# A change to a kernel

A Trainium2 kernel in raw Bass. Each change is traced through the code before it is run; then its result is given, and at the end why.

## The inputs

From the reference program:

~~~python
kernel_name = 'mk_gnn_preln_d1_gnn_r32_a49891'
_drawn_inputs = setup_inputs
def setup_inputs(seed: int=0):
    np.random.seed(seed)
    _w = jnp.asarray
    def _rec_inputs():
        import jax
        import jax.numpy as jnp
        _gk = jax.random.key(seed)
        x = -0.0006008 + 1.001 * jax.random.normal(jax.random.fold_in(_gk, 1), (3125, 256), jnp.float32)
        src = jax.random.randint(jax.random.fold_in(_gk, 2), (50000,), 0, 3125, jnp.int32)
        dst = jnp.minimum((3125 * jax.random.uniform(jax.random.fold_in(_gk, 3), (50000,)) ** 2.0).astype(jnp.int32), 99999)
        _o = jnp.argsort(dst, stable=True)
        src = src[_o]
        dst = dst[_o]
        return (x, src, dst)
    x, src, dst = _rec_inputs()
    def _L0_gnn_setup():
        import jax, jax.numpy as jnp
        import numpy as np
        N_NODES = 10000
        N_EDGES = 10000
        IN_CH = 256
        LATENT = 128
        OUT_CH = 256
        def _glorot(key, fan_in, fan_out):
            s = jnp.sqrt(2.0 / (fan_in + fan_out)).astype(jnp.float32)
            return jax.random.normal(key, (fan_in, fan_out), dtype=jnp.float32) * s
        def _sage_conv(x, src, dst, Wl, Wr, b):
            n = x.shape[0]
            agg = jax.ops.segment_sum(x[src], dst, num_segments=n)
            deg = jax.ops.segment_sum(jnp.ones_like(dst, dtype=x.dtype), dst, num_segments=n)
            mean = agg / jnp.maximum(deg, 1.0)[:, None]
            return mean @ Wl + x @ Wr + b
        key = jax.random.key(seed)
        ks = jax.random.split(key, 16)
        x = jax.random.normal(ks[0], (N_NODES, IN_CH), dtype=jnp.float32)
        edge_index = jax.random.randint(ks[1], (2, N_EDGES), 0, N_NODES, dtype=jnp.int64)
        dims = [(IN_CH, 2 * LATENT), (2 * LATENT, LATENT), (LATENT, 2 * LATENT), (2 * LATENT, OUT_CH)]
        params = {}
        for i, (fi, fo) in enumerate(dims, start=1):
            params[f'Wl{i}'] = _glorot(ks[2 + 3 * (i - 1)], fi, fo)
            params[f'Wr{i}'] = _glorot(ks[3 + 3 * (i - 1)], fi, fo)
            params[f'b{i}'] = jnp.zeros((fo,), dtype=jnp.float32)
        return {'x': x, 'edge_index': edge_index, **params}
    _L0_gnn_all = _L0_gnn_setup()
    _L0_gnn_in = {k: v for k, v in _L0_gnn_all.items() if k in ('Wl1', 'Wr1', 'b1', 'Wl2', 'Wr2', 'b2', 'Wl3', 'Wr3', 'b3', 'Wl4', 'Wr4', 'b4')}
    del _L0_gnn_all
    return {'x': x, 'src': src, 'dst': dst, 'L0_gnn_Wl1': _L0_gnn_in['Wl1'], 'L0_gnn_Wr1': _L0_gnn_in['Wr1'], 'L0_gnn_b1': _L0_gnn_in['b1'], 'L0_gnn_Wl2': _L0_gnn_in['Wl2'], 'L0_gnn_Wr2': _L0_gnn_in['Wr2'], 'L0_gnn_b2': _L0_gnn_in['b2'], 'L0_gnn_Wl3': _L0_gnn_in['Wl3'], 'L0_gnn_Wr3': _L0_gnn_in['Wr3'], 'L0_gnn_b3': _L0_gnn_in['b3'], 'L0_gnn_Wl4': _L0_gnn_in['Wl4'], 'L0_gnn_Wr4': _L0_gnn_in['Wr4'], 'L0_gnn_b4': _L0_gnn_in['b4']}
def setup_inputs(seed=0):
    import zlib
    import numpy as np
    out = dict(_drawn_inputs(seed))
    spreads = {'L0_gnn_b1': (0.0, 0.1),
     'L0_gnn_b2': (0.0, 0.1),
     'L0_gnn_b3': (0.0, 0.1),
     'L0_gnn_b4': (0.0, 0.1)}
    factors = {}
    for name, (base, spread) in spreads.items():
        noise = np.random.default_rng([zlib.crc32(name.encode()), seed]).standard_normal(out[name].shape)
        drawn = base * np.exp(spread * noise) if base else spread * noise
        out[name] = jnp.asarray(drawn.astype(out[name].dtype))
    for name, factor in factors.items():
        out[name] = (out[name] * factor).astype(out[name].dtype)
    return out
~~~

## The kernel

This version passes the check below. Parts that the changes do not touch are left out, as marked.

~~~python
import concourse.bass as bass
from concourse import mybir
from contextlib import ExitStack, contextmanager
class Order:
    def __init__(self, engine, semaphore):
        self.engine, self.semaphore, self.count, self.before = engine, semaphore, 0, 0
    def after(self, instruction):
        instruction.then_inc(self.semaphore, 1)
        self.count += 1
        self.engine.wait_ge(self.semaphore, self.before + self.count)
    @contextmanager
    def rounds(self, done_rounds, per_round, n_rounds):
        start = self.count
        self.before, self.count = done_rounds * per_round + start, 0
        yield
        assert self.count == per_round, (self.count, per_round)
        self.before, self.count = 0, start + per_round * n_rounds
def sage_stack_kernel(nc, x, src, dst, Wl1, Wr1, b1, Wl2, Wr2, b2, Wl3, Wr3, b3, Wl4, Wr4, b4, out):
    f32, f16, bf16, i32 = mybir.dt.float32, mybir.dt.float16, mybir.dt.bfloat16, mybir.dt.int32
    ALU, ACT, AX = mybir.AluOpType, mybir.ActivationFunctionType, mybir.AxisListType
    P = 128
# ... lines 22 to 24 left out
    NT = -(-N // P)
# ... lines 26 to 29 left out
    NCH = NFULL + 1
    assert NFULL * TPC == NT - 1 and 0 < TAIL <= P
# ... lines 32 to 39 left out
    assert RP <= P and 96 <= RWIDE
    ET = -(-E // P)
    WIN = 8
    PAIRS = -(-N // (2 * WIN))
    NWIN = 2 * PAIRS
    WPC = CH // WIN
    WTAIL = NWIN - NFULL * WPC
    KEYS = WIN * NT
    NPAD = NWIN * WIN
    PAD_DST = 4095
    SRC_MID, DST_MID = 1562, 1563
    BLOCKS = -(-N // WIN)
    BATCH = 4
# ... lines 53 to 55 left out
    WINDOWS = ([(4 * i, 4) for i in range(THIN)]
               + [(WIN * i, WIN) for i in range(THIN_BLOCKS, BLOCKS)])
    NW_ = len(WINDOWS)
    STEPS = ([16, 7, 6, 5, 5] + [4] * 4 + [3] * 14 + [2] * 127 + [1] * NW_)[:NW_]
    PAIR_WINDOWS = [[] for _ in range(PAIRS)]
    for w_, (d0_, _) in enumerate(WINDOWS):
        PAIR_WINDOWS[d0_ // (2 * WIN)].append(w_)
# ... lines 63 to 67 left out
    def steps_of(pairs):
        return sum(STEPS[w] for pair in pairs for w in PAIR_WINDOWS[pair])
    def cost_of(pairs):
        return sum(STEPS[w] * (P + NT * WINDOWS[w][1]) for pair in pairs for w in PAIR_WINDOWS[pair])
    ORDER = [NFULL - 1, NFULL] + list(range(NFULL - 2, -1, -1))
    assert NCH % 2 == 1 and NCH >= 5
    DUE = {-1: ORDER[0:1], 0: ORDER[1:3], **{q: [ORDER[q + 1]] for q in range(2, NCH - 2)}}
    FILLS = {q: [w for c in DUE.get(q, []) for w in pairs_of(c)] for q in range(-1, NCH)}
    spread = pairs_of(ORDER[-1])
    even = sum(cost_of(FILLS[q] + spread * (q == 2)) for q in range(2, NCH)) / (NCH - 3)
    for q in range(2, NCH - 2):
        more = []
        while cost_of(FILLS[q] + more + spread[-1:]) <= even:
            more.insert(0, spread.pop())
        FILLS[q] += more
    FILLS[NCH - 2] = spread
    DUE[NCH - 2] = [ORDER[-1]]
    FILL = [w for q in range(-1, NCH) for w in FILLS[q]]
    FILL_AT = {w: i for i, w in enumerate(FILL)}
    HOT_AT = {w: steps_of(FILL[:FILL_AT[w]]) for w in FILL}
    NSTEPS = sum(STEPS)
    NSTEPS += NSTEPS % 2
# ... lines 90 to 105 stand in the diff
    PIECES = [(0, FIRST), (FIRST, NEXT), (NEXT, middle), (middle, len(STEP))]
    LATE_N = max(b - a for a, b in PIECES[2:]) + 1 & -2
    LATE_TILES = -(-LATE_N // P)
    LAST_ROW = RP * RG - 1
    CUT, MID = window_at(ORDER[0] * WPC), window_at(ORDER[2] * WPC)
    MID_BLOCK = ORDER[2] * WPC
    assert FIRST <= 64 and NEXT - FIRST <= 128 and LATE_N <= 400
    assert BOUNDS - CUT <= 80 and CUT - MID <= 112 and MID <= 512 and MID_BLOCK < THIN_BLOCKS
    assert KEYS <= 256 and P <= KEYS
    RUNS = []
    for at_, (w, i) in enumerate(STEP):
        if i:
            continue
        k = STEPS[w]
        piece = next(j for j, (a, b) in enumerate(PIECES) if a <= at_ < b)
        assert at_ + k <= PIECES[piece][1]
        r = RUNS[-1] if RUNS else None
        if r and r[2] == k and r[0] + r[1] == w and r[4] == piece and WINDOWS[r[0]][1] == WINDOWS[w][1]:
            r[1] += 1
        else:
            RUNS.append([w, 1, k, at_, piece])
    AHEAD = 2
    BY_STEPS = 3
    CUT_SLOT = 2 * CH
    STEP_AT = {w: at for at, (w, i) in enumerate(STEP) if i == 0}
    def edge_cuts(c):
        sums, parts, slot, at = [], [], 0, 0
        for pair in pairs_of(c):
            for w in PAIR_WINDOWS[pair]:
                (d0, wide), k, first = WINDOWS[w], STEPS[w], STEP_AT[w]
                size = k * (wide + 1)
                if at + size > CUT_SLOT:
                    slot, at = slot + 1, 0
                p = parts[-1] if parts else None
                joined = p and p[0] + p[1] == first and p[2] == slot and p[4] == wide
                if joined:
                    p[1] += k
                else:
                    parts.append([first, k, slot, at, wide])
                r = sums[-1] if sums else None
                if joined and r[4:] == [k, wide]:
                    r[3] += 1
                else:
                    sums.append([d0 - c * CH, slot, at, 1, k, wide])
                at += size
        assert slot < 2
        return sums, parts
    FOURS = []
    for w, k in enumerate(STEPS[:MID]):
# ... lines 155 to 157 left out
    assert all(k == 1 for k in STEPS[MID:])
# ... lines 159 to 161 left out
    assert TAIL <= TWIN and TWIN + TAIL <= P
    STACK = TWIN + TAIL
    BEFORE = [sum(min(TPC, NT - c * TPC) for c in ORDER[:j]) for j in range(NCH + 1)]
    def script(q):
        steps = [("step", (w, i)) for w in FILLS[q] for i in range(steps_of([w]))]
# ... lines 167 to 176 left out
        slots = [1 if kind in ("sum", "half") else LIN_SLOTS * (q != 2) for kind, _ in work]
        first, last = 0, len(work) - 2 * AHEAD
        if q == 0:
            first, last = 2 * FIRST_STEPS_K, len(work)
        events, taken = [], 0
        for i, item in enumerate(work):
            events.append(item)
            upto = max(0, min(len(steps), -(-len(steps) * sum(slots[first:i + 1]) // sum(slots[first:last]))))
            events += steps[taken:upto]
            taken = upto
        assert taken == len(steps)
        return events + [("summed", NT - 1)]
    def filled_after(q):
        return sum(len(FILLS[p]) for p in range(-1, q + 1))
    def hots_after(q):
        return steps_of(FILL[:filled_after(q)])
    FIRST_STEPS_K = 5
    LIN_K, NARROW_K, TURN_K = 2, 10, 18
    FIRST_LIN_K, FIRST_NARROW_K = (2, 5), 13
    LIN_SLOTS = 2
    TUSED = RP * (REACH // P)
    TCOLS = TUSED + 2 * BATCH
    H0_SCALE = 2048.0
    FP16_ROOM = 32768.0
    EPS = 1e-5
    ctx = ExitStack()
    with ctx:
        def sb(name, shape, dt):
            return ctx.enter_context(nc.sbuf_tensor(name, shape, dt))
        def pb(name, shape, dt):
            return ctx.enter_context(nc.psum_tensor(name, shape, dt))
        def sem(name):
# ... lines 209 to 224 stand in the diff
        minus_one = sb("minus_one", [P, 2], f16)
        plan_all = sb("plan", [P, 2 * NWIN], i32)
        plan = plan_all[0:1, :].rearrange("p (w a) -> p w a", a=2)
        W3 = plan_all[:, 0:2 * D].bitcast(f32).rearrange("p (a n) -> p a n", a=2)
        b4rows = plan_all[:, 2 * D:3 * D].bitcast(f32)
        heavy = sb("heavy", [1, NCH], i32)
        W14 = sb("W14", [P, 2, 2, D], f32)
        Wl2_sb = sb("Wl2_sb", [P, 2, F2], f32)
        aggT = sb("aggT", [P, 2, CH], f32)
        selfT = sb("selfT", [P, 2, CH], f32)
        newT = sb("newT", [P, 2, CH], f32)
        partsT = sb("partsT", [P, 2, CH], f16)
        newH = sb("newH", [P, TPC, 2, D], f16)
        rdeg = sb("rdeg", [P, CH], f32)
        ident16 = sb("ident16", [P, P], f16)
        columns = sb("columns", [P, 12], f32)
        bT = columns[:, 0:5]
        scale = columns[:, 5:8]
        unscale = columns[:, 8:12]
        upper = newH[:, TPC // 2:TPC, :, :].rearrange("p t h f -> p (t h f)")
# ... lines 245 to 252 left out
        def region(first, last, rows_):
            return taker([[k, first // 2, last // 2] for k in rows_])
        def taker(room):
            def take(*shape):
                size = 1
                for n in shape:
                    size *= n
                r = next(r for r in room if r[1] + size <= r[2])
                at = counts[:, r[0], :].bitcast(f32)[:, r[1]:r[1] + size]
                r[1] += size
# ... lines 263 to 274 left out
        assert WR2 + max(HALF, (NT - IN_EARLY) * 2 * D) <= early.shape[-1] and HALF + IN_EARLY * 2 * D <= NT * 2 * D
# ... lines 276 to 301 left out
        def row(k, at, n):
            return counts[:, k, at:at + n]
# ... lines 304 to 319 left out
        below_high = counts[:, 0:RG, early_cols:early_cols + BOUNDS - CUT]
        chosen_first = counts[:, 0:RG, early_cols + 80:early_cols + 80 + FIRST]
        below_mid = counts[:, 0:RG, early_cols + 144:early_cols + 144 + CUT - MID]
        NEXT_EVEN = NEXT - FIRST + 1 & -2
        chosen_next = counts[:, 0:RG, early_cols + 256:early_cols + 256 + NEXT_EVEN]
# ... lines 325 to 336 left out
        step_four = halves(nook, 2 * (max(STEPS) // 2 + 1))
# ... lines 338 to 340 left out
        W3s = [lasting(D) for _ in range(2)]
        Wr2s = lasting(2, F2)
        ones32 = lasting(P)
        bias_rows = [lasting(D) for _ in range(3)]
        heavy_f = nook(NCH)
        stats = nook(TPC, 6)
        moments = [nook(TPC, 2) for _ in range(NCH)]
        spare = nook(D // 2).bitcast(f16)
        eps = nook(1)
        wsq1 = [lasting(2, D) for _ in range(2)]
        wsq2 = [lasting(2, F2) for _ in range(2)]
        wsq3 = [lasting(D) for _ in range(2)]
        norm1 = [lasting(D) for _ in range(2)]
        norm2 = [lasting(F2) for _ in range(2)]
        norm3 = [lasting(D) for _ in range(2)]
# ... lines 356 to 360 left out
        window_ps = pb("window_ps", [P, 2, 512], f32)
# ... lines 362 to 410 left out
        cuts_made = sem("cuts_made")
# ... lines 412 to 425 left out
        hot_made = sem("hot_made")
# ... lines 427 to 453 left out
        H_stored = sem("H_stored")
# ... lines 455 to 491 left out
        def over_places(eng, do, first, places=NCH):
            do(1, 1 - first)
            do(2, first)
            with eng.Fori(1, (places - 1) // 2) as i:
                do(2 * i + 1, 1 - first)
                do(2 * i + 2, first)
# ... lines 498 to 503 left out
        assert len(FILLS[-1]) == 32
# ... lines 505 to 514 left out
        def cuts_of(part):
            first, n, slot, at, wide = part
            return cuts[slot][:, at:at + n * (wide + 1)].rearrange("p (s d) -> p s d", d=wide + 1)
        def wait_h0T(eng, *places):
            for j in places or range(NCH):
                eng.wait_ge(h0T_stored[j], 16)
        def h0_ps(j):
            if j < 3:
                return lin_ps[:, 0, :], lin_ps[:, 1, :]
            return (degree_ps, turn_bank) if j % 2 else (window_ps[:, 0, :], window_ps[:, 1, :])
# ... lines 525 to 549 left out
        def _(sp):
# ... lines 551 to 582 left out
            for i, b in enumerate((b1, b2, b3)):
                small(bias_rows[i][:, 0:b.shape[0]],
                      b.rearrange("(o n) -> o n", o=1).broadcast_to([P, b.shape[0]]))
            assert nw == NW
# ... lines 587 to 592 left out
            for l in (1, 2, 3, 4):
# ... lines 594 to 600 left out
                def double_tail(q):
                    n = size_of(chunk_at(q))[0]
                    sp.wait_ge(chunk_begun, q + 1)
                    sp.dma_start(counts[TWIN:TWIN + TAIL, NT - 1, chunk_cols(chunk_at(q), n)],
                                 counts[0:TAIL, NT - 1, chunk_cols(chunk_at(q), n)]).then_inc(tail_doubled, 16)
                def load_rdeg(q, l=l):
                    c = chunk_at(q)
                    n, t = size_of(c)
                    sp.dma_start(rdeg[:, 0:n], rdeg_d[0:1, chunk_cols(c, n)].broadcast_to([P, n])
# ... lines 610 to 653 left out
                def first_loads(l):
                    sp.wait_ge(hT_stored[l - 1], 16 * (NCH - 1))
                    load_self(0, l)
                    if l == 2:
                        sp.wait_ge(rdeg_stored, 16 * BY_STEPS)
                        sp.wait_ge(rdeg_row_stored, 16 * (NCH - BY_STEPS))
# ... lines 660 to 662 left out
                def after(q, last=False):
                    if l == 1 and not last:
                        double_tail(q + 1)
                    if last and l == 4:
                        for i in range(TPC):
                            sp.wait_ge(rows_made[i], 1)
                            c = ORDER[-1]
                            sp.dma_start(out[c * CH + i * P:c * CH + (i + 1) * P, :],
                                         newT[:, :, :].rearrange("p a b -> p (a b)")[:, i * D:(i + 1) * D]
                                         ).then_inc(last_stored, 16)
                        return
                    sp.wait_ge(lin_done[l], both(q + 1, LIN[l], 1 if l == 4 else LIN[l]))
                    if last and l < 4:
                        first_loads(l + 1)
                    if not last:
                        load_self(q + 1)
                        if l > 1:
                            sp.wait_ge(agg_scaled[l], AGG[l] * (q + 1))
                            load_rdeg(q + 1)
                    if l == 1 and isinstance(q, int) and q == 0:
                        for j in range(3, NCH):
# ... lines 684 to 689 stand in the diff
                        store_new(q)
                        if l == 1 and BY_STEPS <= q + 1 < NCH:
                            store_rdeg_row(q + 1)
                        if l == 1 and not last:
                            store_H(q)
                    else:
                        store_out(q)
                        if not last:
                            load_x4(q + 1)
                if l == 1:
                    double_tail(0)
                    for j in range(3):
                        store_h0T(j)
                    load_self(0)
                else:
                    sp.wait_ge(hT_stored[l - 1], 16 * NCH)
                if l == 2:
                    for i, w in enumerate((Wl3, Wr3)):
                        sp.dma_start(W3[:, i, :], w).then_inc(late_loaded, 16)
                    sp.dma_start(b4rows, b4.rearrange("(o n) -> o n", o=1).broadcast_to([P, D])
# ... lines 710 to 717 left out
                if l == 1:
                    for q in range(2, NCH - 2):
                        after(q)
                    sp.wait_ge(degree_inverted, BY_STEPS)
                    for q in range(BY_STEPS):
# ... lines 723 to 734 left out
        def _(pool):
# ... lines 736 to 749 left out
            numbers(cut_at[:, :], [[NT, WIN + 2]])
            fill(minus_one[:, :], -1.0)
            numbers(bound_high, [[WIN, BOUNDS - CUT]], base=WIN * WPC * ORDER[0] - DST_MID)
# ... lines 753 to 755 left out
            numbers(bound_mid[:, THIN - MID:], [[WIN, CUT - THIN]], base=4 * THIN - DST_MID)
            fill(eps, EPS / H0_SCALE ** 2)
            assert made == CONSTS_RANK
            def step_keys(of, n, k, w):
                d0, wide = WINDOWS[w]
                numbers(of, [[-NT * wide, n], [0, k]], base=NT * (DST_MID - d0))
            numbers(number_twice, [[1, RG], [0, 2]], rows=RG)
            numbers(step_four, [[SPAN, step_four.shape[-1]]])
            numbers(numbers_to, [[1, KEYS]])
# ... lines 765 to 768 left out
            assert made == CONSTS_NEXT
# ... lines 770 to 774 left out
            assert made == CONSTS_TURN
            fill(edge_key[:, TUSED:], float(NT * PAD_DST))
            fill(edge_src[:, TUSED:], 0.0)
# ... lines 778 to 786 left out
            assert made == CONSTS, (made, CONSTS)
            fill(ones32, 1.0)
            g = nc.gpsimd
            for w, n, k, at, piece in RUNS:
                if piece > 1:
                    d0, wide = WINDOWS[w]
                    at -= PIECES[piece][0]
                    g.iota(win_key_late[piece - 2][:, at:at + n * k], pattern=[[-NT * wide, n], [0, k]],
# ... lines 795 to 804 left out
                for j in range(LATE_TILES):
                    n = min(P, b - a - j * P)
                    at = i * LATE_TILES + j
                    g.indirect_dma_start(gathered_rows[i][j][0:n, :], None, rows_d[:, :],
                                         bass.IndirectOffsetOnAxis(first_row[0:n, at:at + 1], 0)
                                         ).then_inc(rows_gathered[i], 16)
            for q in range(BY_STEPS, NCH):
                pool.wait_ge(agg_scaled[1], 2 * q)
                if q > BY_STEPS:
                    pool.wait_ge(rdeg_row_stored, 16 * (q - BY_STEPS))
                g.memset(rdeg[:, :], 0.0).then_inc(rdeg_cleared, 1)
            pool.wait_ge(late_loaded, LATE)
            def bias_x(q):
                n, t = size_of(chunk_at(q))
                pool.wait_ge(x4_loaded, 16 * (q + 1))
                for i in range(t):
                    q = P if n == CH else n
                    nc.gpsimd.tensor_tensor(x4[0:q, i, :], x4[0:q, i, :], b4rows[0:q, :], ALU.add
                                            ).then_inc(x4_biased, 1)
            bias_x(0)
# ... lines 825 to 832 stand in the diff
        def load_heavy(eng, regs, part):
            chunks = slice(ORDER[2], NCH) if part == 0 else slice(0, ORDER[2])
            eng.wait_ge(plan_made, 3 * part + 3)
            eng.load(regs[1][chunks], heavy[0:1, chunks])
        def heavy_windows(eng, c, regs, do):
            n_heavy = eng.snap(regs[1][c], min_val=0, max_val=WPC)
            with eng.If(n_heavy > 0):
                with eng.Fori(0, n_heavy) as i:
                    w = (c * WPC + i).with_bounds(min_val=0, max_val=NWIN - 1)
                    eng.load(regs[0], plan[0:1, bass.ds(w, 1), :])
                    do(w, eng.snap(regs[0][0], min_val=0, max_val=ET - 1),
                       eng.snap(regs[0][1], min_val=1, max_val=ET // BATCH + 1))
        @block.vector
        def _(dve):
            order = Order(dve, dve_order)
            v = nc.vector
            v.memset(x_in[NFULL][:, 0, :], 0.0).then_inc(tail_cleared, 1)
            def row_starts(n):
                return dst_rows[0:RP, 0:REACH].rearrange("p (g e) -> p g e", e=FINE)[:, :, 0:n]
            def bcast_pairs(table, n):
                return table[0:RP, :, :].unsqueeze(2).broadcast_to([RP, RG, n // 2, 2])
            def bcast_groups(row, n):
                return row.rearrange("p (n d) -> p n d", d=2).unsqueeze(1).broadcast_to([RP, RG, n // 2, 2])
            dve.wait_ge(dst_loaded, 16 * EDGE_DMAS)
            v.tensor_single_scalar(first_twice[0:RP, :, :], row_starts(1).broadcast_to([RP, RG, 2]), -float(DST_MID),
                                   ALU.add).then_inc(rows_found, 1)
            v.tensor_single_scalar(row_first[0:RP, :].unsqueeze(2), row_starts(1), -float(DST_MID), ALU.add
# ... lines 860 to 905 left out
            def bases(of, into, first):
                for w, n, k, at, piece in RUNS:
                    if piece == of:
                        cols = slice(at - first, at - first + n * k)
                        ins = v.tensor_tensor(into[0:RP, cols].rearrange("p (n k) -> p n k", k=k),
                                              lo[0:RP, w:w + n].unsqueeze(2).broadcast_to([RP, n, k]),
                                              step_four[0:RP, 0:k].unsqueeze(1).broadcast_to([RP, n, k]), ALU.add)
                order.after(ins)
            def choose_early(piece, picks, n):
# ... lines 915 to 920 left out
                v.tensor_tensor(picks[0:RP, :, :].rearrange("p g (n d) -> p g n d", d=2),
                                bcast_groups(base_early[0:RP, at:at + n], n), bcast_pairs(number_twice, n),
                                ALU.is_equal).then_inc(steps_chosen, 1)
# ... lines 924 to 933 left out
            def twice(row, n):
                return row.unsqueeze(2).broadcast_to([P, n, 2])
# ... lines 936 to 939 left out
            def step_keys(turn, piece, win_key, key, tile):
# ... lines 941 to 945 left out
                v.tensor_tensor(step_key[:, a:b, :], twice(key[:, 0:n], n), twice(tile[:, 0:n], n), ALU.add
                                ).then_inc(step_tables, 1)
            def early_tables(piece):
# ... lines 949 to 954 left out
                v.tensor_copy(step_src[:, a:b, :], twice(within_i[:, 0:n], n))
                step_keys(piece, piece, step_win_key[:, a:b], key_part, tile_i)
                dve.wait_ge(step_tables, piece + 1)
            def edge_tables():
                dve.wait_ge(src_whole, 1)
                cut_sources(whole[1], within_i, tile_i, TUSED)
                v.tensor_copy(edge_src[:, 0:TUSED], within_i[:, 0:TUSED])
                v.scalar_tensor_tensor(out=edge_key[:, 0:TUSED], in0=table_ps(2, TUSED)[1], scalar=float(NT),
# ... lines 963 to 981 left out
            def plan_rounds(first, rounds, at, n):
                order.after(v.tensor_single_scalar(first[0:1, :], first[0:1, :], SPAN.bit_length() - 1,
                                                   ALU.logical_shift_right))
                v.tensor_copy(plan[0:1, at:at + n, 0], first[0:1, 0:n]).then_inc(plan_made, 1)
                order.after(v.tensor_tensor(rounds[0:1, :], first[0:1, 1:n + 1], first[0:1, 0:n], ALU.subtract))
                order.after(v.tensor_single_scalar(rounds[0:1, :], rounds[0:1, :], float(BATCH), ALU.add))
                v.tensor_single_scalar(plan[0:1, at:at + n, 1], rounds[0:1, :], BATCH.bit_length() - 1,
# ... lines 989 to 1054 left out
                order.after(v.tensor_reduce(out=tops[:, 2:3], in_=bound, axis=AX.X, op=ALU.max))
                order.after(v.tensor_scalar(tops, tops, 1e-30, 1.0 / FP16_ROOM, ALU.max, ALU.mult))
                order.after(v.reciprocal(tops, tops))
                order.after(v.tensor_single_scalar(scale[:, :].bitcast(i32), tops.bitcast(i32), 0x7F800000,
                                                   ALU.bitwise_and))
                v.reciprocal(unscale[:, 1:4], scale[:, :]).then_inc(scales_made, 1)
            choose_early(0, chosen_first, FIRST)
            choose_early(1, chosen_next, NEXT_EVEN)
            h0_moments(0)
            early_tables(0)
            regs = heavy_registers(dve, "dve")
            batches = dve.alloc_register("dve_batches")
            keys_made = dve.alloc_register("dve_keys")
            noted = dve.alloc_register("dve_noted")
            dve.reg_mov(batches, 0)
            dve.reg_mov(keys_made, 0)
            dve.reg_mov(noted, 0)
            def step(w, i):
                at = HOT_AT[w] + i
                group = GROUP_OF[at]
# ... lines 1075 to 1087 stand in the diff
                last.then_inc(hot_made, 1)
            def heavy_of(q):
                if not DUE.get(q):
                    return
                done = hots_after(q)
                dve.wait_ge(hot_used, done)
                def rounds(w, first, n):
                    dve.wait_ge(batch_used, dve.snap(batches, min_val=0, max_val=NWIN * ET) + 1)
                    v.tensor_scalar(heavy_key, win_number[:, bass.ds(w, 1)], -float(KEYS), float(NT * DST_MID),
                                    ALU.mult, ALU.add).then_inc(heavy_key_made, 1)
                    dve.reg_add(keys_made, keys_made, 1)
                    with dve.Fori(0, n) as r:
                        made = dve.snap(batches, min_val=0, max_val=NWIN * ET) + 1
                        keys = dve.snap(keys_made, min_val=1, max_val=NWIN)
                        tile = (first + BATCH * r).with_bounds(min_val=0, max_val=TCOLS - BATCH)
                        dve.wait_ge(heavy_key_made, keys)
                        dve.wait_ge(batch_used, made)
                        v.tensor_tensor(heavy_src,
                                        numbers_to[:, 0:P].unsqueeze(1).broadcast_to([P, BATCH, P]),
                                        edge_src[:, bass.ds(tile, BATCH)].unsqueeze(2).broadcast_to(
                                            [P, BATCH, P]), ALU.is_equal)
                        for j in range(BATCH):
                            last = v.tensor_scalar(heavy_keys[:, j, :], numbers_to,
                                                   edge_key[:, bass.ds(tile + j, 1)], heavy_key, ALU.subtract,
                                                   ALU.is_equal)
                        last.then_inc(batch_made, 1)
                        dve.reg_add(batches, batches, 1)
                def note(c, w):
                    dve.wait_ge(rdeg_cleared, ORDER.index(c) + 1 - BY_STEPS)
                    dve.reg_add(noted, noted, 1)
                    dve.wait_ge(heavy_summed, dve.snap(noted, min_val=1, max_val=NWIN))
                    v.tensor_reduce(out=rdeg[:, bass.ds((w - c * WPC).with_bounds(min_val=0, max_val=WPC - 1) * WIN, WIN)],
                                    in_=degree_ps[:, 0:KEYS].rearrange("p (t w) -> p w t", w=WIN), axis=AX.X,
                                    op=ALU.add).then_inc(heavy_noted, 1)
                for c in DUE[q]:
                    if ORDER.index(c) < BY_STEPS:
                        heavy_windows(dve, c, regs, rounds)
                    else:
                        heavy_windows(dve, c, regs, lambda w, first, n: (rounds(w, first, n), note(c, w)))
                dve.wait_ge(batch_used, dve.snap(batches, min_val=0, max_val=NWIN * ET) + 1)
                if q + 1 >= BY_STEPS:
                    dve.wait_ge(heavy_noted, dve.snap(noted, min_val=0, max_val=NWIN) + 1)
            def cut_steps(q):
# ... lines 1131 to 1134 left out
                for part in parts:
                    first, n, _, _, wide = part
                    ins = v.tensor_tensor(cuts_of(part),
                                          step_key[:, first:first + n, 0:1].broadcast_to([P, n, wide + 1]),
                                          cut_at[:, 0:wide + 1].unsqueeze(1).broadcast_to([P, n, wide + 1]), ALU.is_ge)
                ins.then_inc(cuts_made, 1)
            def take_degrees(q):
                dve.wait_ge(cuts_summed, q - BY_STEPS + 1)
                dve.wait_ge(rdeg_cleared, q - BY_STEPS + 1)
                v.scalar_tensor_tensor(out=rdeg[:, :], in0=degree_ps[:, :], scalar=1.0, in1=rdeg[:, :], op0=ALU.max, op1=ALU.max
                                       ).then_inc(degrees_taken, 1)
            def invert_degrees(q, part):
                cols = slice(part * P, (part + 1) * P)
                dve.wait_ge(degrees_taken, q - BY_STEPS + 1)
                ins = v.reciprocal(rdeg[:, cols], rdeg[:, cols])
                if part == TPC - 1:
                    ins.then_inc(rdeg_made, 1)
            def scale_agg(l, q, bank):
# ... lines 1153 to 1159 left out
                for h in range(AGG[l]):
                    dve.wait_ge(agg_done[l], AGG[l] * q + h + 1)
                    v.scalar_tensor_tensor(out=aggT[:, h, 0:n], in0=(agg_ps, window_ps)[bank][:, h, 0:n],
# ... lines 1163 to 1196 left out
            for i, w in enumerate(FILLS[-1]):
                if i in between:
                    between[i]()
                for j in range(steps_of([w])):
# ... lines 1201 to 1211 left out
            for q in range(NCH):
                for kind, k in script(q):
# ... lines 1214 to 1218 left out
                        continue
                    if q == 0 and k in first_round:
                        first_round[k]()
                    if 1 <= q < BY_STEPS and k == DEGREE_K:
                        degrees(q)
                    if BY_STEPS <= q + 1 < NCH - 1 and k == CUT_AHEAD_K:
                        cut_steps(q + 1)
                    if q == NCH - 1 and k == CUT_K:
                        cut_steps(q)
                    if q >= BY_STEPS and k == TAKE_K + 3 * (q == NCH - 1):
                        take_degrees(q)
                    if q >= BY_STEPS and k - 3 * (q == NCH - 1) in INVERT_K:
                        invert_degrees(q, INVERT_K.index(k - 3 * (q == NCH - 1)))
                    if q == 1 and k in second_round:
                        second_round[k]()
                    if q >= 2 and k == LOW_K:
                        low_part(1, q - 1, 0)
                    if q >= 2 and k == COPY_K:
                        copy_turned(1, q - 1, 0)
                if q == 1:
# ... lines 1239 to 1244 stand in the diff
            def add_out(q):
                n, t = size_of(chunk_at(q))
                dve.wait_ge(x4_biased, both(q + 1, TPC, 1))
                if not isinstance(q, int) or q > 0:
                    dve.wait_ge(out_stored, 16 * q)
                else:
                    dve.wait_ge(hT_stored[3], 16 * NCH)
                rows_ = P if n == CH else n
                o = newT[:, :, :].rearrange("p a b -> p (a b)").rearrange("p (t f) -> p t f", t=TPC)
                for g, (at, k) in enumerate(((0, 2), (2, 2)) if n == CH else ((0, 1),)):
                    dve.wait_ge(lin_done[4], both(q, 2, 1) + g + 1)
                    v.tensor_tensor(o[0:rows_, at:at + k, :],
                                    lin_ps[0:rows_, g, 0:k * D].rearrange("p (t f) -> p t f", t=k),
                                    x4[0:rows_, at:at + k, :], ALU.add).then_inc(out_made, 1)
            for l in (2, 3, 4):
                def place(q, bank):
                    n, t = size_of(chunk_at(q))
                    scale_agg(l, q, bank)
                    if l == 2:
# ... lines 1264 to 1282 left out
            def scale_half(bank, g):
                cols = slice(g * HALF_CH, (g + 1) * HALF_CH)
                for h in range(2):
                    dve.wait_ge(agg_done[4], 2 * (NCH - 1) + 2 * g + h + 1)
                    v.scalar_tensor_tensor(out=aggT[:, h, cols], in0=(agg_ps, window_ps)[bank][:, h, cols],
# ... lines 1288 to 1304 left out
        def _(act):
# ... lines 1306 to 1360 left out
            def step(w, i):
                if i < steps_of([w]) - 1:
                    return
                act.wait_ge(hot_used, HOT_AT[w] + steps_of([w]))
                a.activation(counts[:, :, 2 * w * WIN:2 * (w + 1) * WIN].rearrange("p t (a w) -> p a t w", a=2),
                             window_ps[:, FILL_AT[w] % 2, 0:2 * KEYS].rearrange("p (a w t) -> p a t w", a=2, w=WIN),
# ... lines 1367 to 1370 left out
            def heavy_of(q):
                def store(w, first, n):
                    act.wait_ge(heavy_counted, act.snap(done_heavy, min_val=0, max_val=NWIN) + 1)
                    a.activation(counts[:, :, bass.ds(w * WIN, WIN)],
                                 window_ps[:, 0, 0:KEYS].rearrange("p (w t) -> p t w", w=WIN),
# ... lines 1376 to 1402 left out
            def high_part(l, q, h):
# ... lines 1404 to 1406 left out
                if l == 1:
                    act.wait_ge(narrow_done, q + 1)
                    if q + 1 >= BY_STEPS and q + 1 < NCH:
                        act.wait_ge(cuts_summed, q + 2 - BY_STEPS)
# ... lines 1411 to 1422 left out
            def spread_sources(piece):
                p0, p1 = PIECES[piece]
                act.wait_ge(within_cut, piece + 2)
                a.activation(step_src[:, p0:p1, :], within_late[:, 0:p1 - p0].unsqueeze(2).broadcast_to(
                    [P, p1 - p0, 2]), ACT.Copy).then_inc(step_sources, 1)
            def first_rows(part, cols, ps):
                act.wait_ge(rank_summed, part)
# ... lines 1430 to 1439 left out
            for i, w in enumerate(FILLS[-1]):
                step(w, steps_of([w]) - 1)
# ... lines 1442 to 1467 left out
            for q in range(NCH):
# ... lines 1469 to 1471 left out
                for kind, k in script(q):
# ... lines 1473 to 1482 left out
                    if k == DEGREE_COPY_K and q < BY_STEPS:
# ... lines 1484 to 1499 left out
        def _(pe):
# ... lines 1501 to 1505 left out
            def select_rows(turn, picks, n, at=0):
                for rows_, ps in zip((src16, dst16), table_ps(turn, n)):
# ... lines 1508 to 1520 left out
            def turn_rows(turn, piece):
                a, b = PIECES[piece]
                pe.wait_ge(rows_gathered[piece - 2], 16 * LATE_TILES)
                for at, ps in zip((P, 0), table_ps(turn, b - a)):
# ... lines 1525 to 1529 left out
            def select_edges():
                for rows_, ps in zip((src16, dst16), table_ps(2, TUSED)):
# ... lines 1532 to 1561 left out
                pe.wait_ge(consts_made, CONSTS + 1)
                if i == 1:
                    pe.wait_ge(degree_inverted, 1)
                for j in range(2):
                    for k in range(halves):
                        last = m(square_ps(i)[:, j * width:(j + 1) * width], ones32,
                                 sq[j][:, k, :] if halves == 2 else sq[j], start=(k == 0), stop=(k == halves - 1))
                last.then_inc(squares_summed, 1)
            def open_window(bank):
                m(window_ps[:, bank, 2 * KEYS:2 * KEYS + 2], ones16[:, :], ones16[:, 0:2], start=True, stop=False)
            def close_window(bank, done):
                m(window_ps[:, bank, 2 * KEYS:2 * KEYS + 2], ones16[:, :], ones16[:, 0:2], start=False,
                  stop=True).then_inc(done, 1)
            def step(pair, i):
                at, k = FILL_AT[pair], HOT_AT[pair] + i
                if i == 0 and at >= 2:
                    pe.wait_ge(window_stored, at - 1)
                w, j = STEP[k]
                group = GROUP_OF[k]
                first, n, wide = HOTS[group]
# ... lines 1582 to 1589 stand in the diff
            done_heavy = pe.alloc_register("pe_heavy")
            noted = pe.alloc_register("pe_noted")
            pe.reg_mov(batches, 0)
            pe.reg_mov(done_heavy, 0)
            pe.reg_mov(noted, 0)
            pe.sem_inc(batch_used, 1)
            pe.sem_inc(heavy_stored, 1)
            pe.sem_inc(heavy_noted, 1)
            def heavy_of(q):
                if not DUE.get(q):
                    return
                pe.wait_ge(window_stored, filled_after(q))
                def add(w, first, n):
                    pe.wait_ge(heavy_stored, pe.snap(done_heavy, min_val=0, max_val=NWIN) + 1)
                    open_window(0)
                    with pe.Fori(0, n):
                        pe.wait_ge(batch_made, pe.snap(batches, min_val=0, max_val=NWIN * ET) + 1)
                        for j in range(BATCH):
                            last = m(window_ps[:, 0, 0:KEYS], heavy_src[:, j, :], heavy_keys[:, j, :], start=False,
                                     stop=False)
# ... lines 1610 to 1613 left out
                def count(c, w):
                    place = ORDER.index(c)
                    pe.wait_ge(heavy_stored, pe.snap(done_heavy, min_val=0, max_val=NWIN) + 1)
                    if place == BY_STEPS:
                        pe.wait_ge(rdeg_made, BY_STEPS)
                    else:
                        pe.wait_ge(degrees_taken, place - BY_STEPS)
                    pe.wait_ge(heavy_noted, pe.snap(noted, min_val=0, max_val=NWIN) + 1)
                    m(degree_ps[:, 0:KEYS], ones16[:, :], counts[:, :, bass.ds(w * WIN, WIN)], start=True, stop=True
                      ).then_inc(heavy_summed, 1)
                    pe.reg_add(noted, noted, 1)
                for c in DUE[q]:
                    if ORDER.index(c) < BY_STEPS:
                        heavy_windows(pe, c, regs, add)
                    else:
                        heavy_windows(pe, c, regs, lambda w, first, n: (add(w, first, n), count(c, w)))
                pe.wait_ge(heavy_stored, pe.snap(done_heavy, min_val=0, max_val=NWIN) + 1)
                if q + 1 >= BY_STEPS:
# ... lines 1632 to 1689 left out
            def turn(l, q, h):
# ... lines 1691 to 1694 left out
                if n == CH:
                    for i in range(t):
                        for part in range(2):
                            last = nc.tensor.transpose(turn_ps[:, 2 * i + part, :],
                                                       partsT[:, part, i * P:(i + 1) * P], ident16[:, :])
# ... lines 1700 to 1702 left out
            def add_half(bank, k, g):
# ... lines 1704 to 1707 left out
                for h in range(2):
                    for part in range(parts):
                        last = m((agg_ps, window_ps)[bank][:, h, cols], tile[:, part, h * P:(h + 1) * P],
                                 counts[0:rows_, k, c * CH + g * HALF_CH:c * CH + (g + 1) * HALF_CH],
                                 start=k == 0 and part == 0, stop=k == NT - 1)
# ... lines 1713 to 1718 left out
            def add_sources(l, q, bank, k, first, final, halves=None):
# ... lines 1720 to 1727 left out
                for h in halves or range(AGG[l]):
                    for part in range(parts):
                        last = m((agg_ps, window_ps)[bank][:, h, 0:n], tile[:, part, h * P:(h + 1) * P],
                                 counts[0:rows_, k, chunk_cols(c, n)], start=first and part == 0,
                                 stop=final and part == parts - 1)
                        if l == 1 and first and h == 0 and part == 0:
# ... lines 1734 to 1736 left out
            def add_degrees(q):
# ... lines 1738 to 1746 left out
                for i in range(t):
                    for k in range(NT):
                        of = slice(0, TAIL if k == NT - 1 else P)
                        last = m(lin_ps[0:rows_, 0, 2 * i:2 * i + 2], counts[of, k, bass.ds((c * TPC + i) * P, rows_)],
                                 ones16[of, 0:2], start=(k == 0), stop=(k == NT - 1))
                last.then_inc(degree_done, 1)
            def sum_cuts(q):
                pe.wait_ge(cuts_made, q - BY_STEPS + 1)
                if q == BY_STEPS:
                    pe.wait_ge(rdeg_made, BY_STEPS)
                else:
                    pe.wait_ge(degrees_taken, q - BY_STEPS)
                for col, slot, at, n, k, wide in edge_cuts(ORDER[q])[0]:
                    size = wide + 1
                    of = cuts[slot][:, at:at + n * k * size].rearrange("p (n k d) -> p n k d", k=k, d=size)
                    for i in range(k):
                        for j, one in enumerate((ones16[:, :], minus_one[:, 0:1].broadcast_to([P, P]))):
                            last = m(degree_ps[:, col:col + n * wide], one, of[:, :, i, j:j + wide],
                                     start=(i == 0 and j == 0), stop=(i == k - 1 and j == 1))
                last.then_inc(cuts_summed, 1)
            def turn_degrees(q):
# ... lines 1768 to 1772 left out
                for i in range(t):
                    last = m(degree_ps[:, i * P:i * P + rows_], rdeg_columns[0:rows_, q, i:i + 1].broadcast_to([rows_, P]),
                             ident32[0:rows_, 0:rows_], start=True, stop=True)
                last.then_inc(degree_turned, 1)
            for i, w in enumerate(FILLS[-1]):
# ... lines 1778 to 1781 left out
                if i == len(FILLS[-1]) - 2:
                    load_heavy(pe, regs, 0)
                for j in range(steps_of([w])):
                    step(w, j)
            heavy_of(-1)
            for q in range(NCH):
# ... lines 1788 to 1791 left out
                if q < BY_STEPS:
# ... lines 1793 to 1797 left out
                for kind, k in script(q):
# ... lines 1799 to 1810 left out
                    if k == 1 and 0 < q < BY_STEPS:
# ... lines 1812 to 1858 left out
            for l in (2, 3, 4):
# ... lines 1860 to 1873 left out
                left = [do for _, dos in sorted(rest(l - 1, NCH - 1).items()) for do in dos]
# ... lines 1875 to 1929 left out
~~~

## The check

Each version is built for the chip and then run in the instruction-level simulator with its race detector on. The run must end, and the outputs must be finite and agree with the reference within bounds. A version can fail by a data race, a semaphore race, a deadlock, NaN or inf, wrong values, a read of memory that it has not written, or a refusal by the build. The simulator fills memory that was never written with NaN and refuses most reads of bytes that still belong to an earlier tile. The race detector takes semaphore waits and drains, with what follows from them, as order. Queue order serves between TensorE's matmuls and transposes, except in the row-tile case below; on another engine it does not order a compute instruction's write after an earlier compute instruction's read, whatever the distance. It also counts as data races, when nothing orders them, two engines on one PSUM bank and 32-partition quadrant, reads included; two matmuls from different row tiles of one tiling mode into one bank and quadrant; and two Pool instructions in which different Q7 cores both read or both write the same 16 partitions, the cores being counted from each operand's start partition. A wait on an engine's compute instruction covers its earlier compute instructions. Most reads of SBUF or PSUM bytes last written under another tensor's name are refused, padding included.

## Change 1, to the kernel above

~~~diff
--- before.py
+++ after.py
@@ -90,16 +90,23 @@
     STEP = [(w, i) for pair in FILL for w in PAIR_WINDOWS[pair] for i in range(STEPS[w])]
     RINGS = {WIN: 3, WIN // 2: 4}
     GROUPS = 3
+    SPREAD = 8
+    SPREAD_COLS = 2 * P
+    SPREAD_FROM = steps_of([w for q in range(-1, 2) for w in FILLS[q]])
+    SPREAD_TO = steps_of([w for q in range(-1, NCH - 2) for w in FILLS[q]])
+    assert all(2 * WIN * w >= SPREAD_COLS for q in range(2, NCH - 2) for w in FILLS[q])
+    assert GROUPS * SPREAD <= NT and NT * WIN // 2 <= P
     HOTS, GROUP_OF = [], {}
     ends = {steps_of([w for q in range(-1, p) for w in FILLS[q]]) for p in range(0, NCH + 1)}
     for at_, (w, _) in enumerate(STEP):
         wide = WINDOWS[w][1]
-        if at_ in ends or not HOTS or HOTS[-1][2] != wide or HOTS[-1][1] == RINGS[wide]:
+        room = SPREAD if SPREAD_FROM <= at_ < SPREAD_TO else RINGS[wide]
+        if at_ in ends or not HOTS or HOTS[-1][2] != wide or HOTS[-1][1] == room:
             HOTS.append([at_, 0, wide])
         HOTS[-1][1] += 1
         GROUP_OF[at_] = len(HOTS) - 1
-    SRC_SLOT = max(n * P for n in RINGS.values())
-    KEY_SLOT = max(n * NT * w for w, n in RINGS.items())
+    assert all(wide < WIN for at_, _, wide in HOTS if SPREAD_FROM <= at_ < SPREAD_TO)
+    HOT_SLOT = max(n * (P + (NT * w if w == WIN else P)) for w, n in RINGS.items())
     FIRST = steps_of(FILLS[-1])
     NEXT = FIRST + steps_of(FILLS[0])
     middle = next(at for at, (w, i) in enumerate(STEP) if i == 0 and 2 * at >= NEXT + len(STEP))
@@ -209,16 +216,26 @@
             return ctx.enter_context(nc.semaphore(name))
         counts = sb("counts", [P, NT, NPAD], f16)
         H = sb("H", [P, NT, 2, D], f16)
-        sizes = [GROUPS * SRC_SLOT, GROUPS * KEY_SLOT, KEYS, TCOLS, 2 * NSTEPS, 2 * TCOLS, 2 * NSTEPS]
+        sizes = [GROUPS * HOT_SLOT, KEYS, TCOLS, 2 * TCOLS, 4 * NSTEPS]
         early = sb("early", [P, sum(sizes)], f16)
         place = [sum(sizes[:i]) for i in range(len(sizes) + 1)]
         part = [early[:, place[i]:place[i + 1]] for i in range(len(sizes))]
-        hot_src = part[0].rearrange("p (g n) -> p g n", g=GROUPS)
-        hot_key = part[1].rearrange("p (g n) -> p g n", g=GROUPS)
-        numbers_to = part[2].bitcast(bf16)
-        edge_src = part[3].bitcast(bf16)
-        step_src, step_key = (part[i].bitcast(bf16).rearrange("p (s d) -> p s d", d=2) for i in (4, 6))
-        edge_key = part[5].bitcast(f32)
+        hots = part[0].rearrange("p (g n) -> p g n", g=GROUPS)
+        numbers_to = part[1].bitcast(bf16)
+        edge_src = part[2].bitcast(bf16)
+        edge_key = part[3].bitcast(f32)
+        step_both = part[4].bitcast(bf16).rearrange("p (s a d) -> p s a d", a=2, d=2)
+        step_src, step_key = (step_both[:, :, i, :] for i in range(2))
+        def hots_of(group):
+            first, n, wide = HOTS[group]
+            if SPREAD_FROM <= first < SPREAD_TO:
+                k = group % GROUPS * SPREAD
+                return counts[:, k:k + n, 0:2 * P].rearrange("p r (a k) -> p r a k", a=2)
+            return hots[:, group % GROUPS, 0:n * 2 * P].rearrange("p (r a k) -> p r a k", r=n, a=2)
+        def wide_hots_of(group):
+            n = HOTS[group][1]
+            at = hots[:, group % GROUPS, :]
+            return at[:, 0:n * P], at[:, n * P:n * (P + KEYS)]
         WR2 = 2 * 2 * F2
         Wr2_sb = early[:, 0:WR2].bitcast(f32).rearrange("p (k n) -> p k n", k=2)
         cut_at = sb("cut_at", [P, WIN + 2], bf16)
@@ -684,6 +701,7 @@
                             store_h0T(j)
                     if l == 1 and isinstance(q, int) and q == NCH - 2:
                         sp.wait_ge(H_stored, 16 * (NCH - 2))
+                        sp.wait_ge(cuts_made, NCH - BY_STEPS)
                         for j in range(NCH - 2):
                             load_H(j)
                     if l < 4:
@@ -825,8 +843,8 @@
             bias_x(1)
             with pool.Fori(2, NCH) as q:
                 bias_x(q)
-        heavy_src = hot_src[:, 0, 0:BATCH * P].rearrange("p (r n) -> p r n", r=BATCH)
-        heavy_keys = part[1][:, 0:BATCH * KEYS].rearrange("p (r n) -> p r n", r=BATCH)
+        heavy_src = part[0][:, 0:BATCH * P].rearrange("p (r n) -> p r n", r=BATCH)
+        heavy_keys = part[0][:, BATCH * P:BATCH * (P + KEYS)].rearrange("p (r n) -> p r n", r=BATCH)
         def heavy_registers(eng, name):
             return ([eng.alloc_register(f"{name}_plan{i}") for i in range(2)],
                     [eng.alloc_register(f"{name}_heavy{c}") for c in range(NCH)])
@@ -1075,13 +1093,20 @@
                 first, n, wide = HOTS[group]
                 if at > first:
                     return
-                keys = NT * wide
                 if group >= GROUPS:
                     before, m, _ = HOTS[group - GROUPS]
                     dve.wait_ge(hot_used, before + m)
-                for hot, table, size in ((hot_src, step_src, P), (hot_key, step_key, keys)):
+                if wide < WIN:
+                    pairs = numbers_to[:, 0:P].rearrange("p (n d) -> p n d", d=2)
+                    v.tensor_tensor(
+                        hots_of(group).rearrange("p r a (n d) -> p r a n d", d=2),
+                        pairs.unsqueeze(1).unsqueeze(1).broadcast_to([P, n, 2, P // 2, 2]),
+                        step_both[:, at:at + n, :, :].unsqueeze(3).broadcast_to([P, n, 2, P // 2, 2]),
+                        ALU.is_equal).then_inc(hot_made, 1)
+                    return
+                for hot, table, size in zip(wide_hots_of(group), (step_src, step_key), (P, KEYS)):
                     last = v.tensor_tensor(
-                        hot[:, group % GROUPS, 0:n * size].rearrange("p (r n d) -> p r n d", r=n, d=2),
+                        hot.rearrange("p (r n d) -> p r n d", r=n, d=2),
                         numbers_to[:, 0:size].rearrange("p (n d) -> p n d", d=2).unsqueeze(1).broadcast_to(
                             [P, n, size // 2, 2]),
                         table[:, at:at + n, :].unsqueeze(2).broadcast_to([P, n, size // 2, 2]), ALU.is_equal)
@@ -1239,6 +1264,7 @@
                     load_heavy(dve, regs, 1)
                     dve.wait_ge(step_tables, 5)
                     dve.wait_ge(step_sources, 2)
+                    wait_h0T(dve)
                 heavy_of(q)
             low_part(1, NCH - 1, 0)
             copy_turned(1, NCH - 1, 0)
@@ -1582,8 +1608,12 @@
                 key0, keys, r = (WINDOWS[w][0] - 2 * WIN * pair) * NT, NT * wide, k - first
                 if k == first:
                     pe.wait_ge(hot_made, group + 1)
-                m(window_ps[:, at % 2, key0:key0 + keys], hot_src[:, group % GROUPS, r * P:(r + 1) * P],
-                  hot_key[:, group % GROUPS, r * keys:(r + 1) * keys], start=(j == 0), stop=(j == STEPS[w] - 1)
+                if wide < WIN:
+                    one_src, one_key = hots_of(group)[:, r, 0, :], hots_of(group)[:, r, 1, 0:keys]
+                else:
+                    one_src, one_key = (hot[:, r * size:(r + 1) * size]
+                                        for hot, size in zip(wide_hots_of(group), (P, KEYS)))
+                m(window_ps[:, at % 2, key0:key0 + keys], one_src, one_key, start=(j == 0), stop=(j == STEPS[w] - 1)
                   ).then_inc(hot_used, 1)
             regs = heavy_registers(pe, "pe")
             batches = pe.alloc_register("pe_batches")
~~~

### Trace

1. The diff, hunk by hunk.
 - Constants: `SPREAD`, `SPREAD_FROM/TO`, new grouping `room`, `HOT_SLOT`, three asserts.
 - `early`: five parts instead of seven. Source and key one-hots share a slot, and `step_src`/`step_key` are interleaved in `step_both`. `hots_of` puts some groups into `counts[:, k:k+n, 0:256]`.
 - SP: one more wait, `cuts_made` against `NCH - BY_STEPS`, before `load_H`.
 - `heavy_src`, `heavy_keys`: both in `part[0]` now, `heavy_keys` at a new place.
 - DVE `step`: one 5-dim `tensor_tensor` for narrow groups, two for wide ones.
 - DVE: `wait_h0T(dve)` at the end of round 1.
 - PE `step`: operands come from the new views.

2. Numbers. N=3125 gives NT=25, TAIL=53. With chunks of 512, NFULL=6, NCH=7, ORDER=[5,6,4,3,2,1,0], KEYS=200. `DUE` is -1:[5], 0:[6,4], 2:[3], 3:[2], 4:[1], 5:[0]. BY_STEPS=3.

3. Does `assert all(2 * WIN * w >= SPREAD_COLS ...)` hold? Chunks 3 to 0 have 128 windows of width 4 each. Steps are chunk 0: 39+16+42+105*2=307; chunk 1: 22*2+106=150; chunks 2 and 3: 128 each. The sum is 713, and `even` is 713/4=178.25 in units of one narrow step. A pair at the end of chunk 0 costs 8. Round 2 takes 6 pairs (176), round 3 takes 6, round 4 takes 3 (174). Fifteen pairs, 31 down to 17; 16*17=272 >= 256. Holds. `GROUPS * SPREAD` = 24 <= 25 and 100 <= 128 hold.

4. Does `assert all(wide < WIN ...)` hold? The region is rounds 2 to 4, chunks 3, 2, 1 and part of 0. `MID_BLOCK < THIN_BLOCKS` puts the thin limit above destination 2048, so all are thin. `SPREAD_FROM` and `SPREAD_TO` are prefix sums at p=2 and p=5, both in `ends`, so no group straddles the boundary.

5. Slots in `early`. `HOT_SLOT` = max(3*328, 4*256) = max(984, 1024) = 1024. A wide group fills at most 984, a narrow one at most 1024. Old hot total was 3*(512+600)=3336 columns, new 3072, so `early` shrinks by 264. Could `WR2 + max(HALF, (NT - IN_EARLY) * 2 * D) <= early.shape[-1]` now fail? `IN_EARLY` and `HALF` are on lines left out. The old layout had `step_key` last, and the new wait suggests that `load_H` formerly ended below the part of it that `cut_steps(6)` reads, which would leave room; this stays a small risk, not a finding.

6. Heavy buffers: source 0..511, keys 512..1311, inside 3072. They overlap hot slots 0 and 1. `heavy_of` waits `hot_used` for all steps so far before writing, and ends on `batch_used`, so neither direction overlaps a PE read. Closed.

7. The merged DVE instruction. The output is `[P, n, 2, 64, 2]`, with four free dims as written. The Trainium skill names a layout of three 3-D patterns and says an operand is step/count pairs in a 4-D layout. Do the operands fit? In `early` the output is one contiguous run; in `counts` it is [NPAD, n],[1, 256]. The numbers input is [0, n],[0, 2],[1, 128]. In `step_both`, s steps by 4 and a by 2, so they fold to [2, 2n], followed by [0, 64],[1, 2]: three dims. All three fold to at most three free dims, which the interleaving makes possible. Whether the builder folds them is not printed; a residual risk of refusal remains. Logical shapes agree, and both inputs are bf16 in SBUF.

8. Values. A narrow key one-hot now has 128 columns, 0..127, against 100 before. PE takes `[:, r, 1, 0:keys]` with keys=100, so keys outside the window that match 100..127 are never read. The source one-hot is unchanged. Wide group: source at r*128, key at n*128 + r*200, with n from `HOTS[group][1]` on both engines. Agree.

9. Semaphores. `hot_made` rises once per group on either path: the narrow path's `then_inc` then `return`, the wide path's `last.then_inc`. PE waits `group + 1`. Before reuse DVE waits `hot_used` through group-3, all of it earlier in the common script, even with groups of 8. First spread group, a middle one and the last behave alike; slots start at rows 0, 8 and 16, the last ending at 24. No cycle.

10. Who else owns `counts[:, 0:24, 0:256]` in rounds 2 to 4? ACT stores pairs >= 17 then, columns >= 272. PE aggregates chunks 4, 3 and 2 there. `double_tail` touches row 24 only. In round 5 ACT stores low pairs over the one-hots only after `hot_used` reaches `HOT_AT[w] + steps`, which covers every earlier matmul of the spread groups; the Trainium skill states that matmuls complete in program order. ACT writes all 25 rows, so no one-hot survives in a pair's columns. Closed.

11. Scratch carved out of `counts` (`nook`, `lasting`, h0T staging). Before round 2 DVE waits `step_tables` 5, `step_sources` 2, the plan, and now all seven `h0T_stored`. That covers key tables, sources and staged stores. The rooms of `lasting` and `rdeg_columns` are on lines left out, so a scratch used in round 2 cannot be excluded by print.

12. Can `wait_h0T(dve)` hang? Places 0 to 2 are stored ahead of `after(0)`; 3 to 6 in `after(0)`, which needs `lin_done[1]` of place 0 and `chunk_begun` 2. Both are produced by round 1 work that precedes DVE's end of round 1: `low_part` for later places runs in the following round. No printed cycle.

13. Can SP's new wait hang? `cut_steps` runs in rounds 2, 3 and 4 for places 3, 4 and 5, and in round 6 for place 6: four increments, equal to NCH-BY_STEPS=4. SP blocks in `after(5)` until round 6. By then `double_tail(6)` and `load_self(6)` are already issued. What DVE and PE need before `CUT_K` in round 6 comes from `after(4)` or earlier: `store_rdeg_row(5)` gives 48 for pool's last memset, and `store_new(4)` and `store_H(4)` free the buffers. `store_rdeg_row(6)` itself follows the inversion in round 6. No cycle shows in the printed lines.

14. Why that wait matters: `step_key` now lies among bytes that the H load may overwrite, and `cut_steps(6)` reads it. DVE's increment at completion comes before the load. The PE reads of hot slots are covered by `lin_done` of place 5, queued after `heavy_of(5)`. Closed.

15. Writes of interleaved halves: ACT writes `step_src`, DVE `step_key`, in disjoint 4-byte pairs, so no shared bytes. The merged read in rounds 2 to 4 follows `step_sources` 2 and `step_tables` 5. In early rounds the source half is written by DVE's `tensor_copy` before `step_keys`, and `dve.wait_ge(step_tables, piece + 1)` orders both before the read.

16. Forecast. No fault is met in the printed lines. The riskiest new access is the one-hots in `counts[:, 0:24, 0:256]`; `wait_h0T(dve)` closes it on the front and ACT's `hot_used` wait at the back. The remaining doubts are unseen scratch in those columns, the assert on `early`, and folding of the 5-dim operands. A pass is expected.

Verdict before the run: it passes the check (chance of passing: 77 in 100).

### Result

The version passed the check. It also gave the right result on a Trainium2 chip.

## Why change 1 passed

A near version failed with a data race:

~~~text
RaceCondition: Single-core race (core 0)
WRITE(early) without proper synchronization with prior op READ(early) which is DVE instruction #421, but this WRITE is only synchronized with DVE instructions through #417. The current op is SDMA packets on HWDGE queue of SP (qSPDynamicHW) engines 0,1,2,3,4,5,6,7,8,9,10,11,12,13,14,15 (#68 on engine 0).
Prior Instruction I-2050 : DVE TensorTensor out=[dt.float16@newH_set+40:[[2048, 128], [1, 240]]] in=[dt.bfloat16@early_set+6406:[[8040, 128], [4, 48], [0, 5]], dt.bfloat16@cut_at_set:[[10, 128], [0, 48], [1, 5]]] op=AluOpType.is_ge 
[cut]
~~~

From that version to this one:

~~~diff
--- before.py
+++ after.py
@@ -702,4 +702,5 @@
                     if l == 1 and isinstance(q, int) and q == NCH - 2:
                         sp.wait_ge(H_stored, 16 * (NCH - 2))
+                        sp.wait_ge(cuts_made, NCH - BY_STEPS)
                         for j in range(NCH - 2):
                             load_H(j)
~~~

The easiest place to break was the H load against the last cut reads. `step_both` interleaves the two tables, so `step_key` starts within the first four of its columns instead of filling the last `2 * NSTEPS` of `early`. `cut_steps(NCH - 1)` reads it in round 6, while SP issues `load_H` in `after(NCH - 2)`.

The near version's message names that pair. A DVE `TensorTensor` with `is_ge` reads `early` with step 4, 48 steps by 5, against `cut_at`. The write is an SP-queue DMA into `early`. That DMA was ordered only through DVE #417, and the read is #421. The step of 4 is the `step_both` layout, so the message fits `cut_steps`.

The sole differing line, `sp.wait_ge(cuts_made, NCH - BY_STEPS)`, waits for 4. `cut_steps` raises `cuts_made` in rounds 2, 3, 4 and 6, so 4 means the last read is complete. It cannot block those reads on the printed lines: the row stores, up to `store_rdeg_row(5)`, precede it and give the 48 that the last clearing needs.

The deciding rule is the check's: semaphore waits order a DMA against an engine read. The exact columns written by `load_H` stand on lines left out; the message supplies the overlap.

The trace in hindsight. The forecast was right. Steps 13 and 14 decided it: four increments meet the wait, and the wait holds the H load behind `cut_steps(6)`.

Recounted: slots 984 and 1024, `early` smaller by 264 columns, 713/4 = 178.25, 15 pairs moved, lowest column 272.

Step 5 left `IN_EARLY` and `HALF` open and guessed at the old layout's bounds; step 7 left the folding of the operands open; step 11 left unseen scratch in `counts` open. The pass closes the assert, the operand legality and the scratch overlap for the simulator, and the right result on the chip agrees for that run. The kernel before the change passes the check with the old layout and without this wait, so the old layout did not need it.

To carry over. When tables inside a shared buffer are interleaved or moved, list each later DMA that reuses the buffer and check that its waits cover the last reader of every table now in its range, with the increments counted round by round.
